# A change to a kernel

A Trainium2 kernel in raw Bass. Each change is traced through the code before it is run; then its result is given, and at the end why.

## The inputs

From the reference program:

~~~python
kernel_name = 'mk_xattn_ffn_d1_seqx_r4_ed9e60'
~~~

The reference program's inputs, by name, type and shape:

~~~text
x: float32 [2, 1024, 256]
ctx_1024: float32 [2, 154, 256]
L0_xattn_Wq: float32 [16, 256, 16]
L0_xattn_bq: float32 [16, 16]
L0_xattn_Wk: float32 [16, 256, 16]
L0_xattn_bk: float32 [16, 16]
L0_xattn_Wv: float32 [16, 256, 16]
L0_xattn_bv: float32 [16, 16]
L0_xattn_Wo: float32 [256, 256]
L0_xattn_bo: float32 [256]
L0_ffn_router_w: float32 [8, 256]
L0_ffn_w1: float32 [8, 1024, 256]
L0_ffn_w2: float32 [8, 256, 1024]
~~~

## The kernel

This version passes the check below. Parts that the changes do not touch are left out, as marked.

~~~python
import math
import numpy as np
import concourse.bass as bass
from concourse import mybir
from contextlib import ExitStack, nullcontext
B, S, D = 2, 1024, 256
KEYS = 154
HEADS, DK = 16, 16
E, HID = 8, 1024
TOK = B * S
P = 128
TILES = TOK // P
# ... lines 13 to 15 left out
GROUPS = HEADS // GH
QUADS = HEADS // 4
PAIRED = HEADS // 2
MACROS = TILES // 2
RING = 4
PAIR = 2 * P
PAIRS = (2 * TOK + E * (PAIR - 1)) // PAIR
SLOTS = 2 * PAIRS
ROW = D + 2
PICKS = 2 * TILES
# ... lines 26 to 30 left out
def xattn_moe_kernel(nc, x, ctxT, wq, bq, wk, bk, wv, bv, wo, bo, rwT, wexp,
                     ident, headmask, before, em8, count, tilecode, lane, out):
    fp32, f32r = mybir.dt.float32, mybir.dt.float32r
    bf16, fp16, i32 = mybir.dt.bfloat16, mybir.dt.float16, mybir.dt.int32
    ALU, ACT, AX = mybir.AluOpType, mybir.ActivationFunctionType, mybir.AxisListType
    rows = nc.dram_tensor("rows", [TOK + P, ROW], fp32).ap()
    qd = nc.dram_tensor("qd", [RING, 2, 32, PAIRED, PAIR], fp32).ap()
    md = nc.dram_tensor("md", [RING, 4 * PAIRED, PAIR], fp32).ap()
    with ExitStack() as ctx:
        def sb(name, shape, dt=fp32):
            return ctx.enter_context(nc.sbuf_tensor(name, shape, dt))
        def sem(name):
            return ctx.enter_context(nc.semaphore(name))
        id_sb = sb("id_sb", [P, P])
        mask_sb = sb("mask_sb", [P, GH])
        before_sb = sb("before_sb", [P, P])
        before_bf = sb("before_bf", [P, P], bf16)
        ones_bf = sb("ones_bf", [P, P], bf16)
        em8_sb = sb("em8_sb", [P, E])
        count_sb = sb("count_sb", [P, P])
        tilecode_sb = sb("tilecode_sb", [P, PICKS])
        lane_sb = sb("lane_sb", [P, 1])
# ... lines 53 to 61 left out
        XS = sb("XS", [P, TILES * D])
        xs = XS[:, :].rearrange("p (t d) -> p t d", t=TILES)
        LG = sb("LG", [P, TILES, E])
        HT = 2 * HJ * PAIR
        KBW = 2 * W1 + 4 * W2 + HT
        KB = sb("KB", [P, KBW], f32r)
        ws1 = KB[:, 0:2 * W1].rearrange("p (s w) -> p s w", s=2)
# ... lines 69 to 73 left out
        KS = kb_part(0, (B, PAIRED, 2 * KEYS), "b p k", b=B, p=PAIRED)
# ... lines 75 to 78 left out
        VP = sb("VP", [P, (B + 2) * 768 + 5 * 4 * P])
# ... lines 80 to 84 left out
        wraw1 = VP[:, 0:2 * W1].rearrange("p (e w) -> p e w", e=2)
# ... lines 86 to 94 left out
        KT = big[:, o2:o2 + GROUPS * B * KEYS].rearrange("p (g n) -> p g n", g=GROUPS)
# ... lines 96 to 111 left out
        OT = sb("OT", [P, GROUPS, PAIR])
        x1 = sb("x1", [P, 2, 2, D])
        st2 = sb("st2", [P, 2, 2, 6])
        mv2 = sb("mv2", [P, 2, 2, 4])
        xn2 = sb("xn2", [P, 2, 2, D])
# ... lines 117 to 147 stand in the diff
        tok_i = sb("tok_i", [P, SLOTS], i32)
# ... lines 149 to 154 stand in the diff
        t_split = sb("t_split", [1, PAIRS], i32)
        XG = big[:, WB:WB + 4 * ROW].rearrange("p (u c) -> p u c", u=4)
        xgT = sb("xgT", [P, 2, 2, KC, PAIR], f32r)
        wrow = sb("wrow", [P, 4, 2, 4])
        gtok = sb("gtok", [P, 4], i32)
# ... lines 160 to 168 left out
        ps_s = [ctx.enter_context(nc.psum_tensor(f"ps_s{u}", [P, 2, 512], fp32)) for u in range(2)]
# ... lines 170 to 175 stand in the diff
            return ps_a if m == 2 else ps_c
        ps_v = [ps_t[1], ps_t[0]]
        ld_k, ld_v, ld_q, ld_w, ld_c, ld_xa, ld_xb, ld_x0, ld_x1 = (sem(n) for n in
            ("ld_k", "ld_v", "ld_q", "ld_w", "ld_c", "ld_xa", "ld_xb", "ld_x0", "ld_x1"))
        zero_made, zero_stored, wts_made, wts_stored = (sem(n) for n in ("zero_made", "zero_stored", "wts_made", "wts_stored"))
        const_made, v_zeroed, kr_zeroed = (sem(n) for n in ("const_made", "v_zeroed", "kr_zeroed"))
# ... lines 182 to 198 left out
        bT_psum, rec_made, heads_made, hT_psum, OT_made = (sem(n) for n in
            ("bT_psum", "rec_made", "heads_made", "hT_psum", "OT_made"))
        xb_made, wo_psum, x1_made = sem("xb_made"), sem("wo_psum"), sem("x1_made")
        x1_stored = [sem(f"x1_stored{u}") for u in range(2)]
        xr_stored = [sem(f"xr_stored{u}") for u in range(2)]
# ... lines 204 to 212 stand in the diff
        xgT_psum, xgT_made, gtok_made, wr1, wrow_made = (sem(n) for n in
            ("xgT_psum", "xgT_made", "gtok_made", "wr1", "wrow_made"))
        up_psum, hid_made, hidT_lo, xgT_hi = (sem(n) for n in
            ("up_psum", "hid_made", "hidT_lo", "xgT_hi"))
        down_psum, low_made, ys_made, added = sem("down_psum"), sem("low_made"), sem("ys_made"), sem("added")
        dve_passed, pool_passed = sem("dve_passed"), sem("pool_passed")
        block = ctx.enter_context(nc.Block())
        def steps(step, last_steps=None):
            for m in range(0, MACROS if last_steps else MACROS + 2):
                step(m, lambda d: 0 <= m + d < MACROS)
            if last_steps:
                last_steps()
        def by_memory(m):
            return m // RING + int(m % RING > 0)
        LAST = MACROS - 1
        def value_bank(m, n):
            return (ps_s[n][:, 0, :] if m == LAST else (ps_a, ps_c)[n][:, :]).rearrange("p (q n) -> p q n", q=2)
        def tiles_of(t, m):
            return t[2 * m * P:(2 * m + 2) * P, :].rearrange("(i p) d -> p i d", p=P)
        PARTS1 = [slice(k * HID + h * (HID // 2), k * HID + (h + 1) * (HID // 2)) for h in range(2) for k in range(KC)]
        NP1 = len(PARTS1)
# ... lines 234 to 247 left out
        def table(t, s):
            return t[0:1, s:s + 1] if isinstance(s, int) else t[0:1, bass.ds(s, 1)]
# ... lines 250 to 257 left out
        def _(sp):
            sp.dma_start(ctx_sb, ctxT.rearrange("(c p) n -> p c n", p=P)).then_inc(ld_k, 16)
            sp.dma_start(wk_sb, wk.rearrange("(c p) n -> p c n", p=P)).then_inc(ld_k, 16)
            sp.dma_start(bk_sb[:, :], bk.rearrange("(g p) -> p g", p=P),
                         allow_slow_non_contiguous=True).then_inc(ld_k, 16)
# ... lines 263 to 273 left out
            def queries(m):
                u = m % RING
                if by_memory(m) > 1:
                    sp.wait_ge(qs_loaded[u], 32 * (by_memory(m) - 1))
                sp.wait_ge(q_lo_made, m + 1)
                for r in range(4):
                    sp.dma_start(qd[u, :, :, 2 * r:2 * r + 2, :].rearrange("s l g n -> l s g n"),
                                 Q2[32 * r:32 * r + 32, m % 2, :, :, :]).then_inc(qd_stored[u], 16)
            def maxima(m):
                u = m % RING
                if m >= RING:
# ... lines 285 to 306 stand in the diff
                if e:
                    sp.wait_ge(w1_loaded, 16 * e)
                sp.dma_start(wraw1[:, e % 2, :], wexp[e, :, 0:W1]).then_inc(w1_loaded, 16)
                if e >= 2:
                    sp.wait_ge(w2_lo, e - 1)
# ... lines 312 to 321 stand in the diff
            for e in range(2, E):
                load_expert(e)
        @block.gpsimd
        def _(pool):
            pool.memset(ones_bf[:, :], 1.0).then_inc(const_made, 1)
# ... lines 327 to 335 left out
            def wait_alone(s, n):
                pool.wait_ge(s, n)
                if not isinstance(n, int):
                    pool.sem_inc(pool_passed, 1)
# ... lines 340 to 397 left out
            def middle_keys(b):
                pool.wait_ge(km_hi, 2 * b + 2)
                for r in range(4):
                    if r:
                        pool.wait_ge(ks_mid, 4 * b + r)
# ... lines 403 to 408 stand in the diff
            rstd(0, mv1, var1_made, rstd1_made)
# ... lines 410 to 421 left out
            def step(m, has):
# ... lines 423 to 438 left out
                    low_queries(m + 4)
# ... lines 440 to 454 stand in the diff
                                        bass.IndirectOffsetOnAxis(gtok[:, n:n + 1], 0)).then_inc(xg_loaded[u % 2], 16)
# ... lines 456 to 470 stand in the diff
            for h in range(2):
# ... lines 472 to 491 left out
        def _(act):
# ... lines 493 to 595 left out
            def last_heads(i):
# ... lines 597 to 603 stand in the diff
                if i == 0:
# ... lines 605 to 612 stand in the diff
                    last_heads(i)
                for i in range(2):
                    last_xn2T(i)
            def step(m, has):
# ... lines 617 to 646 left out
                            high_keys(1, (j - 1) // 2)
# ... lines 648 to 657 stand in the diff
                act.wait_ge(w1_loaded, 16 * e + 16)
                for cols in PARTS1[2 * h:2 * h + 2]:
                    act.activation(ws1[:, 0, cols], raw(wraw1, e, cols), ACT.Copy).then_inc(w1_hi, 1)
            def split_w2(e, par):
                act.wait_ge(w2_loaded, 16 * e + 16)
                dst = ws2[:, par, 0, :] if isinstance(par, int) else ws2[:, bass.ds(par, 1), 0, :].squeeze(1)
# ... lines 664 to 669 stand in the diff
                for b in banks:
# ... lines 671 to 675 left out
                    act.activation(hid[:, b, :], ps_s[b // 2][:, b % 2, :], ACT.Gelu).then_inc(hid_made, 1)
            def scale_low(s, u, h):
                act.wait_ge(down_psum, 2 * s + h + 1)
                act.wait_ge(wrow_made, s + 1)
                if not isinstance(s, int) or s >= 1:
# ... lines 681 to 688 stand in the diff
            to_split = act.value_load(table(t_split, 0), min_val=0, max_val=E * E - 1)
# ... lines 690 to 709 left out
        def _(dve):
            def wait_alone(s, n):
                dve.wait_ge(s, n)
                if not isinstance(n, int):
                    dve.sem_inc(dve_passed, 1)
# ... lines 715 to 790 left out
            def maxima(m, n):
                i, k = n // 4, n % 4
                dve.wait_ge(s_psum, 8 * m + n + 1)
                dve.tensor_reduce(mx[:, i, :, 2 * k:2 * k + 2].rearrange("p a b -> p b a"),
                                  ps_s[n % 2][:, :, 0:2 * KEYS].rearrange("p b (h k) -> p b h k", h=2),
                                  AX.X, ALU.max).then_inc(mx_made, 1)
# ... lines 797 to 806 left out
            def normalise(m, i):
                dve.wait_ge(bT_psum, 2 * m + i + 1)
                turned = (ps_a, ps_c)[i][:, :].rearrange("p (h c) -> p h c", h=HEADS)
                dve.reciprocal(rec[:, i, :], turned[:, :, DK]).then_inc(rec_made, 1)
                dve.wait_ge(rec_made, 2 * m + i + 1)
                if m >= 1:
                    dve.wait_ge(hT_psum, m)
                dve.tensor_tensor(heads[:, i, :, :], turned[:, :, 0:DK],
                                  rec[:, i, :].unsqueeze(2).to_broadcast([P, HEADS, DK]), ALU.mult).then_inc(heads_made, 1)
            def add_residual(m, i):
                u = m % 2
                dve.wait_ge(wo_psum, 2 * m + i + 1)
                dve.wait_ge(xb_made, m + 1)
                if m >= 2:
                    dve.wait_ge(x1_stored[u], 16 * (m // 2))
                    dve.wait_ge(xn2_made, 2 * (m - 1))
                dve.tensor_tensor(x1[:, u, i, :], (ps_a, ps_c)[i][:, 0:D], xs[:, 2 * m + i, :], ALU.add).then_inc(x1_made, 1)
# ... lines 824 to 850 left out
            def last_statistics(i):
                u = LAST % 2
                dve.wait_ge(x1_made, 2 * LAST + i + 1)
                dve.bn_stats(st2[:, u, i, :], x1[:, u, i, :]).then_inc(st2_made, 1)
                dve.wait_ge(st2_made, 2 * LAST + i + 1)
                dve.bn_aggr(mv2[:, u, i, 0:2], st2[:, u, i, :]).then_inc(mv2_made, 1)
                dve.wait_ge(mv2_made, 2 * LAST + i + 1)
                dve.tensor_scalar(mv2[:, u, i, 2:3], mv2[:, u, i, 1:2], EPS, None, ALU.add).then_inc(var2_made, 1)
            def last_norm(i):
                u = LAST % 2
                dve.wait_ge(rstd2_made, LAST + i + 1)
                if i == 0:
                    dve.wait_ge(xn2_made, 2 * LAST)
                    dve.wait_ge(xr_stored[u], 16 * (LAST // 2))
# ... lines 865 to 885 stand in the diff
                        maxima(m + 2, n)
                if has(-2):
                    dve.wait_ge(lg_psum, m - 1)
                    dve.tensor_copy(LG[:, 2 * (m - 2):2 * (m - 2) + 2, :],
                                    ps_t[0][:, 0:2 * E].rearrange("p (i e) -> p i e", i=2)).then_inc(lg_made, 1)
# ... lines 891 to 896 stand in the diff
                    if has(2):
                        maxima(m + 2, n)
# ... lines 899 to 909 left out
                if has(-1):
# ... lines 911 to 934 stand in the diff
                                       r_st[0:1, :].unsqueeze(1).to_broadcast(wide), ALU.is_ge))
                then(dve.tensor_reduce(t_e[:, :], t_cmp[:, :, :], AX.X, ALU.add))
                then(dve.scalar_tensor_tensor(t_sum[:, :], t_e[:, 1:PAIRS + 1], float(E), t_e[:, 0:PAIRS],
# ... lines 938 to 940 left out
                then(dve.tensor_tensor(t_sum[:, :], t_e[:, 1:PAIRS + 1], t_e[:, 0:PAIRS], ALU.subtract))
                then(dve.scalar_tensor_tensor(t_new[:, 1:PAIRS + 1], t_e[:, 1:PAIRS + 1], -1.0, t_sum[:, :],
# ... lines 943 to 995 stand in the diff
                for n in range(2 * h, 2 * h + 2):
                    cols = PARTS1[n]
                    dve.wait_ge(w1_hi, NP1 * e + n + 1)
                    dve.tensor_tensor(ws1[:, 1, cols], raw(wraw1, e, cols), ws1[:, 0, cols].bitcast(fp32),
                                      ALU.subtract).then_inc(w1_lo, 1)
            def split_w2(e, par):
                dve.wait_ge(w2_hi, e + 1)
# ... lines 1003 to 1020 stand in the diff
                dve.wait_ge(xgT_psum, s + 1)
# ... lines 1022 to 1039 left out
            def low_part(s, u, banks):
                for b in banks:
                    js = slice(2 * b, 2 * b + 2)
                    dve.wait_ge(hid_made, 4 * s + b + 1)
# ... lines 1044 to 1049 stand in the diff
                low_part(0, 0, (2 * h, 2 * h + 1))
                with dve.If(to_split > 0):
# ... lines 1052 to 1077 left out
        def _(pe):
# ... lines 1079 to 1227 left out
            def router(m):
                pe.wait_ge(xn2T_made, m + 1)
                for i in range(2):
                    for c in range(KC):
# ... lines 1232 to 1237 stand in the diff
            q_product(0)
# ... lines 1239 to 1262 left out
            for n in range(5, 8):
# ... lines 1264 to 1269 stand in the diff
                xn2_transposes(LAST - 1)
                router(LAST - 1)
# ... lines 1272 to 1278 stand in the diff
                    wo_product(LAST, i)
                for i in range(2):
                    pe.wait_ge(xn2_made, 2 * LAST + i + 1)
# ... lines 1282 to 1293 left out
            def step(m, has):
# ... lines 1295 to 1346 left out
                if has(0):
                    for j in range(7, 10):
                        turned_scores(m, j)
                        if m == LAST and j == 8:
                            value_sums(m, 0)
# ... lines 1352 to 1372 stand in the diff
                    pe.wait_ge(xgT_made, s)
# ... lines 1374 to 1432 left out
def kernel(x, ctx_1024, L0_xattn_Wq, L0_xattn_bq, L0_xattn_Wk, L0_xattn_bk, L0_xattn_Wv, L0_xattn_bv,
# ... lines 1434 to 1465 left out
    for name, a in data.items():
        arrays[f"in_{name}"] = np.ascontiguousarray(a)
        args.append(nc.dram_tensor(f"in_{name}", a.shape, mybir.dt.from_np(a.dtype), kind="ExternalInput").ap())
# ... lines 1469 to 1472 left out
~~~

## The check

Each version is built for the chip and then run in the instruction-level simulator with its race detector on. The run must end, and the outputs must be finite and agree with the reference within bounds. A version can fail by a data race, a semaphore race, a deadlock, NaN or inf, wrong values, a read of memory that it has not written, or a refusal by the build. The simulator fills memory that was never written with NaN and refuses most reads of bytes that still belong to an earlier tile.

## Change 1, to the kernel above

~~~diff
--- before.py
+++ after.py
@@ -117,31 +117,40 @@
         xn2T = sb("xn2T", [P, KC, PAIR])
         zero = sb("zero", [P, ROW])
         wts = sb("wts", [P, TILES, 2])
-        r_a, r_b, r_o1, r_o2, r_ex = (sb(n, [P, TILES, E]) for n in ("r_a", "r_b", "r_o1", "r_o2", "r_ex"))
-        r_m1 = sb("r_m1", [P, TILES])
-        r_m2 = sb("r_m2", [P, TILES])
+        EARLY = TILES - 4
+        PORTIONS = (slice(0, EARLY), slice(EARLY, TILES))
+        r_a, r_b, r_ex, r_left = (sb(n, [P, TILES, E]) for n in ("r_a", "r_b", "r_ex", "r_left"))
+        r_o = sb("r_o", [P, 2, TILES, E])
+        r_m = sb("r_m", [P, 2, TILES])
         r_c = sb("r_c", [P, TILES])
         r_e2 = sb("r_e2", [P, TILES])
         r_s = sb("r_s", [P, TILES])
-        r_pick = sb("r_pick", [P, TILES + 1, E], bf16)
-        r_rank = sb("r_rank", [P, TILES + 1, E])
-        r_i = sb("r_i", [P, E], i32)
-        r_i2 = sb("r_i2", [P, E], i32)
-        r_n = sb("r_n", [P, E])
-        r_p = sb("r_p", [P, 2, 4 + E])
-        r_st = sb("r_st", [P, E])
-        r_base = sb("r_base", [P, E])
+        r_pick = [sb(f"r_pick{n}", [P, (EARLY, TILES - EARLY + 1)[n], E], bf16) for n in range(2)]
+        r_sum = sb("r_sum", [P, E])
+        r_sum_bf = sb("r_sum_bf", [P, E], bf16)
+        r_at = sb("r_at", [P, 2, TILES, E])
+        r_i = sb("r_i", [1, E], i32)
+        r_i2 = sb("r_i2", [1, E], i32)
+        r_n = sb("r_n", [1, E])
+        r_lower = sb("r_lower", [1, E, E])
+        r_l = sb("r_l", [1, E, E])
+        r_st = sb("r_st", [1, E])
         r_pos = sb("r_pos", [P, 2, TILES])
-        pos_i = sb("pos_i", [P, PICKS], i32)
-        slot_i = sb("slot_i", [P, PICKS], i32)
-        slot_f = sb("slot_f", [P, PICKS])
-        lane_f = sb("lane_f", [P, PICKS])
-        o0 = PICKS * P // 2
-        at_lane = XS[:, 0:o0].bitcast(fp16).rearrange("p (n l) -> p n l", n=PICKS)
-        at_slot, coded = (XS[:, o0 + n * PICKS * PAIRS:o0 + (n + 1) * PICKS * PAIRS].bitcast(fp16)
-                          .rearrange("p (n l) -> p n l", n=PICKS) for n in range(2))
+        pos_i = sb("pos_i", [P, 2, TILES], i32)
+        slot_i = sb("slot_i", [P, 2, TILES], i32)
+        slot_f = sb("slot_f", [P, 2, TILES])
+        lane_f = sb("lane_f", [P, 2, TILES])
+        ES = TOK // P
+        at_lane, coded = [], []
+        for part in PORTIONS:
+            n = part.stop - part.start
+            for kind, o0 in ((at_lane, part.start * D), (coded, part.start * D + n * P)):
+                kind.append(XS[:, o0:o0 + n * P].bitcast(fp16).rearrange("p (k t l) -> p k t l", k=2, t=n))
+        slot_1 = sb("slot_1", [P, 2, TILES, ES], fp16)
+        o_code = sb("o_code", [P, 2, TILES, E], fp16)
         lane_1 = sb("lane_1", [P, 2])
-        pick_code = sb("pick_code", [P, PICKS], fp16)
+        pick_code = sb("pick_code", [P, 2, TILES], fp16)
+        code_c = sb("code_c", [P, SLOTS + ES])
         t_k = sb("t_k", [P, SLOTS, 2])
         t_a = sb("t_a", [P, SLOTS])
         t_b = sb("t_b", [P, SLOTS])
@@ -149,6 +158,7 @@
         t_cmp = sb("t_cmp", [1, PAIRS + 1, E])
         t_e = sb("t_e", [1, PAIRS + 1])
         t_sum = sb("t_sum", [1, PAIRS])
+        t_start = sb("t_start", [1, E], i32)
         t_pair = sb("t_pair", [1, PAIRS], i32)
         t_new = sb("t_new", [1, PAIRS + 1])
         t_used = sb("t_used", [1, 1], i32)
@@ -170,6 +180,9 @@
         ps_t = [ctx.enter_context(nc.psum_tensor(f"ps_t{u}", [P, 512], fp32)) for u in range(2)]
         ps_a = ctx.enter_context(nc.psum_tensor("ps_a", [P, 512], fp32))
         ps_c = ctx.enter_context(nc.psum_tensor("ps_c", [P, 512], fp32))
+        rank_banks = (ps_s[0][:, 1, :], ps_s[1][:, 0, :])
+        codes = ps_s[1][:, 1, 0:E * ES]
+        last_heads_banks = (ps_s[0][:, 1, :], ps_s[0][:, 0, :])
         def turned_maxima(m):
             return (ps_a if m < 2 else ps_c)[0:4 * PAIRED, 0:PAIR]
         def query_bank(m):
@@ -204,9 +217,9 @@
         st2_made, mv2_made, var2_made, rstd2_made, xn2_made = (sem(n) for n in ("st2_made", "mv2_made", "var2_made", "rstd2_made", "xn2_made"))
         xn2T_psum, xn2T_made, lg_psum, lg_made = (sem(n) for n in ("xn2T_psum", "xn2T_made", "lg_psum", "lg_made"))
         r_step, r_shift, r_exp, pick_made, rank_psum = (sem(n) for n in ("r_step", "r_shift", "r_exp", "pick_made", "rank_psum"))
-        at_slot_made, at_lane_made, coded_made, codes_psum = (sem(n) for n in
-            ("at_slot_made", "at_lane_made", "coded_made", "codes_psum"))
+        at_lane_made, coded_made, codes_psum = (sem(n) for n in ("at_lane_made", "coded_made", "codes_psum"))
         lane_made, code_made, pairs_made = sem("lane_made"), sem("code_made"), sem("pairs_made")
+        code_zeroed, starts_made, code_moved = sem("code_zeroed"), sem("starts_made"), sem("code_moved")
         w1_loaded, w1_hi, w1_lo = sem("w1_loaded"), sem("w1_hi"), sem("w1_lo")
         w2_loaded, w2_hi, w2_lo = sem("w2_loaded"), sem("w2_hi"), sem("w2_lo")
         xg_loaded = [sem(f"xg_loaded{u}") for u in range(2)]
@@ -285,22 +298,6 @@
                     sp.wait_ge(nm_loaded[u], 16 * (m // RING))
                 sp.wait_ge(nmT_made, m + 1)
                 sp.dma_start(md[u, :, :], nmT[:, :]).then_inc(md_stored[u], 16)
-            queries(1)
-            queries(2)
-            maxima(0)
-            queries(3)
-            def step(m, has):
-                if has(1):
-                    maxima(m + 1)
-                if has(-2):
-                    sp.wait_ge(x1_made, 2 * (m - 1))
-                    sp.dma_start(tiles_of(out, m - 2), x1[:, m % 2, :, :]).then_inc(x1_stored[m % 2], 16)
-                    sp.wait_ge(xn2_made, 2 * (m - 1))
-                    sp.dma_start(tiles_of(rows, m - 2)[:, :, 0:D], xn2[:, m % 2, :, :]).then_inc(xr_stored[m % 2], 16)
-                if has(4):
-                    queries(m + 4)
-            steps(step)
-            sp.wait_ge(bT_psum, TILES)
             def load_expert(e):
                 if e >= 2:
                     sp.wait_ge(w1_lo, NP1 * (e - 1))
@@ -312,10 +309,28 @@
                 if e:
                     sp.wait_ge(w2_loaded, 16 * e)
                 sp.dma_start(wraw2[:, e % 2, :], wexp[e, :, W1:WB]).then_inc(w2_loaded, 16)
-            load_expert(0)
-            sp.wait_ge(wts_made, 1)
-            sp.dma_start(rows[0:TOK, D:D + 2].rearrange("(t p) c -> p t c", p=P), wts[:, :, :],
-                         allow_slow_non_contiguous=True).then_inc(wts_stored, 16)
+            queries(1)
+            queries(2)
+            maxima(0)
+            queries(3)
+            def step(m, has):
+                if has(1):
+                    maxima(m + 1)
+                if m == MACROS + 1:
+                    sp.wait_ge(bT_psum, TILES)
+                    load_expert(0)
+                if has(-2):
+                    sp.wait_ge(x1_made, 2 * (m - 1))
+                    sp.dma_start(tiles_of(out, m - 2), x1[:, m % 2, :, :]).then_inc(x1_stored[m % 2], 16)
+                    sp.wait_ge(xn2_made, 2 * (m - 1))
+                    sp.dma_start(tiles_of(rows, m - 2)[:, :, 0:D], xn2[:, m % 2, :, :]).then_inc(xr_stored[m % 2], 16)
+                if has(4):
+                    queries(m + 4)
+            steps(step)
+            for n, part in enumerate(PORTIONS):
+                sp.wait_ge(wts_made, n + 1)
+                sp.dma_start(rows[part.start * P:part.stop * P, D:D + 2].rearrange("(t p) c -> p t c", p=P),
+                             wts[:, part, :], allow_slow_non_contiguous=True).then_inc(wts_stored, 16)
             load_expert(1)
             for u in range(2):
                 sp.wait_ge(xg_loaded[u], 32)
@@ -403,6 +418,15 @@
                     pool.tensor_copy(KS[32:64, b, 2 * r:2 * r + 2, :].rearrange("p g k -> p (g k)"),
                                      KM[b][32 * r:32 * r + 32, 0, :, :, :].rearrange("p g a k -> p (g a k)")).then_inc(ks_mid, 1)
                 pool.wait_ge(ks_mid, 4 * b + 4)
+            def pick_codes():
+                pool.wait_ge(ld_c, 80)
+                pool.tensor_scalar(lane_1[:, 0:1], lane_sb[:, :], float(TOK + 1), None, ALU.add).then_inc(lane_made, 1)
+                pool.tensor_scalar(lane_1[:, 1:2], lane_sb[:, :], -1.0, -float(3 * TOK + 1), ALU.mult, ALU.add).then_inc(lane_made, 1)
+                pool.memset(code_c[:, :], 0.0).then_inc(code_zeroed, 1)
+                pool.wait_ge(lane_made, 2)
+                for k in range(2):
+                    pool.tensor_scalar(pick_code[:, k, :], tilecode_sb[:, k * TILES:(k + 1) * TILES],
+                                       float(P) * (1 - 2 * k), lane_1[:, k:k + 1], ALU.mult, ALU.add).then_inc(code_made, 1)
             def next_norm1(m):
                 rstd(m, mv1, var1_made, rstd1_made)
                 norm1(m)
@@ -440,15 +464,15 @@
                 if m == 0:
                     pool.wait_ge(q_lo_made, m + 5)
                     middle_keys(1)
+                if m == 4:
+                    pick_codes()
             steps(step)
-            pool.wait_ge(ld_c, 80)
-            pool.tensor_scalar(lane_1[:, 0:1], lane_sb[:, :], float(TOK + 1), None, ALU.add).then_inc(lane_made, 1)
-            pool.tensor_scalar(lane_1[:, 1:2], lane_sb[:, :], -1.0, -float(3 * TOK + 1), ALU.mult, ALU.add).then_inc(lane_made, 1)
-            pool.wait_ge(lane_made, 2)
-            for k in range(2):
-                picks = slice(k * TILES, (k + 1) * TILES)
-                pool.tensor_scalar(pick_code[:, picks], tilecode_sb[:, picks], float(P) * (1 - 2 * k),
-                                   lane_1[:, k:k + 1], ALU.mult, ALU.add).then_inc(code_made, 1)
+            def first_low_w1():
+                for n, cols in enumerate(PARTS1):
+                    pool.wait_ge(w1_hi, n + 1)
+                    pool.tensor_tensor(ws1[:, 1, cols], wraw1[:, 0, cols], ws1[:, 0, cols].bitcast(fp32),
+                                       ALU.subtract).then_inc(w1_lo, 1)
+            first_low_w1()
             def gather(u, h):
                 n = 2 * (u % 2) + h
                 pool.indirect_dma_start(XG[:, n, :], None, rows,
@@ -456,15 +480,15 @@
             pool.wait_ge(zero_stored, 32)
             for u in range(2):
                 pool.wait_ge(xr_stored[u], 16 * MACROS // 2)
-            pool.wait_ge(wts_stored, 16)
-            pool.wait_ge(gtok_made, 1)
+            pool.wait_ge(wts_stored, 32)
             for u in range(2):
+                pool.wait_ge(gtok_made, u + 1)
                 for h in range(2):
                     gather(u, h)
             for u in range(2):
                 pool.wait_ge(x1_stored[u], 16 * MACROS // 2)
             def left_by(s):
-                wait_alone(gtok_made, s + 2)
+                wait_alone(gtok_made, s + 3)
                 wait_alone(xgT_made, s + 1)
                 wait_alone(wrow_made, s + 1)
             left_by(0)
@@ -597,7 +621,7 @@
                 act.wait_ge(hT_psum, LAST + i + 1)
                 if i == 0:
                     act.wait_ge(wo_psum, 2 * LAST)
-                act.activation(OT[:, :, i * P:(i + 1) * P], ps_s[i][:, 1, 0:D].rearrange("p (g n) -> p g n", g=GROUPS),
+                act.activation(OT[:, :, i * P:(i + 1) * P], last_heads_banks[i][:, 0:D].rearrange("p (g n) -> p g n", g=GROUPS),
                                ACT.Copy).then_inc(OT_made, 1)
             def last_xn2T(i):
                 act.wait_ge(xn2T_psum, LAST + i + 1)
@@ -605,8 +629,14 @@
                     act.wait_ge(lg_psum, LAST)
                 act.activation(xn2T[:, :, i * P:(i + 1) * P], ps_t[i][:, 0:D].rearrange("p (c n) -> p c n", c=KC),
                                ACT.Copy).then_inc(xn2T_made, 1)
+            def shares(n):
+                act.wait_ge(r_shift, 2 * n + 1)
+                act.activation(r_ex[:, PORTIONS[n], :], r_a[:, PORTIONS[n], :], ACT.Exp).then_inc(r_exp, 1)
+                act.wait_ge(r_shift, 2 * n + 2)
+                act.activation(r_e2[:, PORTIONS[n]], r_s[:, PORTIONS[n]], ACT.Exp).then_inc(r_exp, 1)
             def last_steps():
                 evac_values(LAST, 0)
+                shares(0)
                 evac_values(LAST, 1)
                 evac_xn2T(LAST - 1)
                 for i in range(2):
@@ -648,10 +678,6 @@
                 if has(2):
                     evac_maxima(m + 2)
             steps(step, last_steps)
-            act.wait_ge(r_shift, 1)
-            act.activation(r_ex[:, :, :], r_a[:, :, :], ACT.Exp).then_inc(r_exp, 1)
-            act.wait_ge(r_shift, 2)
-            act.activation(r_e2[:, :], r_s[:, :], ACT.Exp).then_inc(r_exp, 1)
             def raw(w, e, cols):
                 return w[:, e % 2, cols] if isinstance(e, int) else w[:, bass.ds(e % 2, 1), cols].squeeze(1)
             def split_w1(e, h):
@@ -664,6 +690,7 @@
                 act.activation(dst, raw(wraw2, e, slice(0, W2)), ACT.Copy).then_inc(w2_hi, 1)
             for h in range(2):
                 split_w1(0, h)
+            shares(1)
             def gelu(s, u, banks):
                 if not isinstance(s, int) or s >= 2:
                     act.wait_ge(down_psum, 2 * (s - 1))
@@ -681,8 +708,18 @@
                     act.wait_ge(ys_made, 2 * s + h - 1)
                 act.activation(y_low[:, h, :], ps_t[h][:, D:2 * D], ACT.Copy,
                                scale=wrow[:, u, h, 3:4]).then_inc(low_made, 1)
-            act.wait_ge(wts_made, 1)
+            act.wait_ge(wts_made, 2)
             act.activation(r_e2[:, 0:1], lane_sb[:, :], ACT.Gelu)
+            act.wait_ge(code_zeroed, 1)
+            act.wait_ge(starts_made, 1)
+            starts = [act.value_load(table(t_start, e), min_val=0, max_val=SLOTS - 2) for e in range(E)]
+            act.wait_ge(codes_psum, 1)
+            act.wait_ge(gtok_made, 1)
+            for e in range(E):
+                if e:
+                    act.wait_ge(code_moved, e)
+                act.activation(code_c[:, bass.ds(starts[e], ES)], codes[:, e * ES:(e + 1) * ES],
+                               ACT.Copy).then_inc(code_moved, 1)
             split_w2(0, 0)
             act.wait_ge(pairs_made, 1)
             read_used(act)
@@ -865,21 +902,11 @@
                     dve.wait_ge(xn2T_psum, LAST - 1)
                 dve.tensor_scalar(xn2[:, u, i, :], x1[:, u, i, :], mv2[:, u, i, 0:1], mv2[:, u, i, 3:4],
                                   ALU.subtract, ALU.mult).then_inc(xn2_made, 1)
-            def last_steps():
-                for i in range(2):
-                    normalise(LAST, i)
-                dve.wait_ge(lg_psum, LAST)
-                dve.tensor_copy(LG[:, TILES - 4:TILES - 2, :],
-                                ps_t[0][:, 0:2 * E].rearrange("p (i e) -> p i e", i=2)).then_inc(lg_made, 1)
-                add_residual(LAST, 0)
-                last_statistics(0)
-                add_residual(LAST, 1)
-                last_norm(0)
-                last_statistics(1)
-                last_norm(1)
-                for i in range(2):
-                    dve.wait_ge(lg_psum, LAST + i + 1)
-                    dve.tensor_copy(LG[:, TILES - 2 + i, :], ps_t[i][:, 0:E]).then_inc(lg_made, 1)
+            done = [0]
+            def then(ins):
+                done[0] += 1
+                ins.then_inc(r_step, 1)
+                dve.wait_ge(r_step, done[0])
             def step(m, has):
                 if has(2):
                     for n in range(3):
@@ -891,6 +918,10 @@
                 if has(-1):
                     for i in range(2):
                         normalise(m - 1, i)
+                if m == LAST:
+                    ranked_consts()
+                    choose(0)
+                    early_sum()
                 for n in range(3, 5):
                     if m == 0:
                         masked_keys(1, n - 3)
@@ -911,24 +942,66 @@
                     for i in range(2):
                         add_residual(m - 1, i)
                     statistics2(m - 1)
-            steps(step, last_steps)
-            done = [0]
-            def then(ins):
-                done[0] += 1
-                ins.then_inc(r_step, 1)
-                dve.wait_ge(r_step, done[0])
-            wide = [P, TILES, E]
-            bc_t = lambda a: a.unsqueeze(2).to_broadcast(wide)
-            bc_e = lambda a: a.unsqueeze(1).to_broadcast(wide)
-            dve.wait_ge(lg_made, MACROS + 1)
-            dve.wait_ge(ld_c, 80)
-            then(dve.tensor_copy(before_bf[:, :], before_sb[:, :]))
-            def top(src, m, o):
-                then(dve.tensor_reduce(m, src, AX.X, ALU.max))
-                then(dve.tensor_tensor(r_b[:, :, :], src, bc_t(m), ALU.is_ge))
-                then(dve.tensor_tensor(r_b[:, :, :], r_b[:, :, :], bc_e(em8_sb[:, :]), ALU.mult))
-                then(dve.tensor_reduce(r_c[:, :], r_b[:, :, :], AX.X, ALU.min))
-                then(dve.tensor_tensor(o, bc_e(em8_sb[:, :]), bc_t(r_c[:, :]), ALU.is_equal))
+            def choose(n):
+                part = PORTIONS[n]
+                lg = LG[:, part, :]
+                wide = [P, part.stop - part.start, E]
+                bc_t = lambda a: a.unsqueeze(2).to_broadcast(wide)
+                bc_e = lambda a: a.unsqueeze(1).to_broadcast(wide)
+                def top(src, k):
+                    then(dve.tensor_reduce(r_m[:, k, part], src, AX.X, ALU.max))
+                    then(dve.tensor_tensor(r_b[:, part, :], src, bc_t(r_m[:, k, part]), ALU.is_ge))
+                    then(dve.tensor_tensor(r_b[:, part, :], r_b[:, part, :], bc_e(em8_sb[:, :]), ALU.mult))
+                    then(dve.tensor_reduce(r_c[:, part], r_b[:, part, :], AX.X, ALU.min))
+                    then(dve.tensor_tensor(r_o[:, k, part, :], bc_e(em8_sb[:, :]), bc_t(r_c[:, part]), ALU.is_equal))
+                dve.wait_ge(lg_made, (MACROS - 2, MACROS + 1)[n])
+                dve.wait_ge(ld_c, 80)
+                top(lg, 0)
+                dve.tensor_tensor(r_a[:, part, :], lg, bc_t(r_m[:, 0, part]), ALU.subtract).then_inc(r_shift, 1)
+                then(dve.scalar_tensor_tensor(r_left[:, part, :], r_o[:, 0, part, :], -3e38, lg, ALU.mult, ALU.add))
+                top(r_left[:, part, :], 1)
+                dve.tensor_tensor(r_s[:, part], r_m[:, 1, part], r_m[:, 0, part], ALU.subtract).then_inc(r_shift, 1)
+                dve.tensor_tensor(r_pick[n][:, 0:part.stop - part.start, :], r_o[:, 0, part, :], r_o[:, 1, part, :],
+                                  ALU.add).then_inc(pick_made, 1)
+            def weights(n):
+                part = PORTIONS[n]
+                dve.wait_ge(r_exp, 2 * n + 2)
+                then(dve.tensor_reduce(r_c[:, part], r_ex[:, part, :], AX.X, ALU.add))
+                then(dve.reciprocal(wts[:, part, 0], r_c[:, part]))
+                dve.tensor_tensor(wts[:, part, 1], r_e2[:, part], wts[:, part, 0], ALU.mult).then_inc(wts_made, 1)
+            def places(n):
+                part = PORTIONS[n]
+                size = part.stop - part.start
+                both = [P, 2, size, E]
+                dve.wait_ge(rank_psum, n + 1)
+                rank = rank_banks[n][:, 0:size * E].rearrange("p (t e) -> p t e", e=E)
+                then(dve.tensor_tensor(r_at[:, :, part, :], rank.unsqueeze(1).to_broadcast(both), r_o[:, :, part, :], ALU.mult))
+                then(dve.tensor_reduce(r_pos[:, :, part], r_at[:, :, part, :], AX.X, ALU.add))
+                then(dve.tensor_copy(pos_i[:, :, part], r_pos[:, :, part]))
+                then(dve.tensor_scalar(slot_i[:, :, part], pos_i[:, :, part], 7, None, ALU.logical_shift_right))
+                then(dve.tensor_scalar(slot_f[:, :, part], slot_i[:, :, part], 0.0, None, ALU.max))
+                then(dve.scalar_tensor_tensor(lane_f[:, :, part], slot_f[:, :, part], -float(P), r_pos[:, :, part],
+                                              ALU.mult, ALU.add))
+            def lanes_of(n, k):
+                part = PORTIONS[n]
+                wide = [P, part.stop - part.start, P]
+                dve.tensor_tensor(at_lane[n][:, k, :, :], count_sb[:, :].unsqueeze(1).to_broadcast(wide),
+                                  lane_f[:, k, part].unsqueeze(2).to_broadcast(wide), ALU.is_equal).then_inc(at_lane_made, 1)
+            def slots_of(n):
+                part = PORTIONS[n]
+                size = part.stop - part.start
+                dve.wait_ge(code_made, 2)
+                then(dve.tensor_tensor(o_code[:, :, part, :], r_o[:, :, part, :],
+                                       pick_code[:, :, part].unsqueeze(3).to_broadcast([P, 2, size, E]), ALU.mult))
+                then(dve.tensor_tensor(slot_1[:, :, part, :],
+                                       count_sb[:, 0:ES].unsqueeze(1).unsqueeze(1).to_broadcast([P, 2, size, ES]),
+                                       slot_f[:, :, part].unsqueeze(3).to_broadcast([P, 2, size, ES]), ALU.is_equal))
+            def codes_of(n, k):
+                part = PORTIONS[n]
+                wide = [P, part.stop - part.start, E, ES]
+                dve.tensor_tensor(coded[n][:, k, :, :].rearrange("p t (e s) -> p t e s", s=ES),
+                                  o_code[:, k, part, :].unsqueeze(3).to_broadcast(wide),
+                                  slot_1[:, k, part, :].unsqueeze(2).to_broadcast(wide), ALU.mult).then_inc(coded_made, 1)
             def first_tables():
                 wide = [1, PAIRS + 1, E]
                 then(dve.tensor_tensor(t_cmp[:, :, :], count_sb[0:1, 0:PAIRS + 1].unsqueeze(2).to_broadcast(wide),
@@ -943,53 +1016,74 @@
                                               ALU.add, ALU.mult))
                 then(dve.scalar_tensor_tensor(t_split[:, :], t_new[:, 0:PAIRS], float(E), t_new[:, 1:PAIRS + 1],
                                               ALU.mult, ALU.add))
-            top(LG[:, :, :], r_m1[:, :], r_o1[:, :, :])
-            dve.tensor_tensor(r_a[:, :, :], LG[:, :, :], bc_t(r_m1[:, :]), ALU.subtract).then_inc(r_shift, 1)
-            then(dve.scalar_tensor_tensor(r_rank[:, 0:TILES, :], r_o1[:, :, :], -3e38, LG[:, :, :], ALU.mult, ALU.add))
-            top(r_rank[:, 0:TILES, :], r_m2[:, :], r_o2[:, :, :])
-            dve.tensor_tensor(r_s[:, :], r_m2[:, :], r_m1[:, :], ALU.subtract).then_inc(r_shift, 1)
-            then(dve.memset(r_pick[:, TILES, :], 0.0))
-            dve.tensor_tensor(r_pick[:, 0:TILES, :], r_o1[:, :, :], r_o2[:, :, :], ALU.add).then_inc(pick_made, 1)
-            dve.wait_ge(r_exp, 2)
-            then(dve.tensor_reduce(r_c[:, :], r_ex[:, :, :], AX.X, ALU.add))
-            then(dve.reciprocal(wts[:, :, 0], r_c[:, :]))
-            dve.tensor_tensor(wts[:, :, 1], r_e2[:, :], wts[:, :, 0], ALU.mult).then_inc(wts_made, 1)
-            dve.wait_ge(rank_psum, 1)
-            then(dve.tensor_copy(r_rank[:, :, :], ps_a[:, 0:(TILES + 1) * E].rearrange("p (t e) -> p t e", e=E)))
-            then(dve.tensor_scalar(r_i[:, :], r_rank[:, TILES, :], float(PAIR - 1), None, ALU.add))
-            then(dve.tensor_scalar(r_i2[:, :], r_i[:, :], 8, None, ALU.logical_shift_right))
-            then(dve.tensor_scalar(r_n[:, :], r_i2[:, :], 1.0, None, ALU.max))
-            then(dve.memset(r_p[:, :, :], 0.0))
-            then(dve.tensor_copy(r_p[:, 0, 4:4 + E], r_n[:, :]))
-            for n, d in enumerate((1, 2, 4)):
-                then(dve.tensor_tensor(r_p[:, 1 - n % 2, 4:4 + E], r_p[:, n % 2, 4:4 + E],
-                                       r_p[:, n % 2, 4 - d:4 + E - d], ALU.add))
-            then(dve.tensor_tensor(r_st[:, :], r_p[:, 1, 4:4 + E], r_n[:, :], ALU.subtract))
-            then(dve.tensor_scalar(r_base[:, :], r_st[:, :], float(PAIR), None, ALU.mult))
-            then(dve.tensor_tensor(r_a[:, :, :], r_rank[:, 0:TILES, :], bc_e(r_base[:, :]), ALU.add))
-            for k, o in ((0, r_o1), (1, r_o2)):
-                then(dve.tensor_tensor(r_b[:, :, :], r_a[:, :, :], o[:, :, :], ALU.mult))
-                then(dve.tensor_reduce(r_pos[:, k, :], r_b[:, :, :], AX.X, ALU.add))
-            then(dve.tensor_copy(pos_i[:, :], r_pos[:, :, :].rearrange("p k t -> p (k t)")))
-            then(dve.tensor_scalar(slot_i[:, :], pos_i[:, :], 7, None, ALU.logical_shift_right))
-            then(dve.tensor_scalar(slot_f[:, :], slot_i[:, :], 0.0, None, ALU.max))
-            dve.tensor_tensor(at_slot[:, :, :], count_sb[:, 0:SLOTS].unsqueeze(1).to_broadcast([P, PICKS, SLOTS]),
-                              slot_f[:, :].unsqueeze(2).to_broadcast([P, PICKS, SLOTS]),
-                              ALU.is_equal).then_inc(at_slot_made, 1)
-            dve.wait_ge(code_made, 2)
-            dve.wait_ge(at_slot_made, 1)
-            dve.tensor_tensor(coded[:, :, :], at_slot[:, :, :],
-                              pick_code[:, :].unsqueeze(2).to_broadcast([P, PICKS, SLOTS]),
-                              ALU.mult).then_inc(coded_made, 1)
-            then(dve.scalar_tensor_tensor(lane_f[:, :], slot_f[:, :], -float(P),
-                                          r_pos[:, :, :].rearrange("p k t -> p (k t)"), ALU.mult, ALU.add))
-            for k in range(4):
-                picks = slice(8 * k, 8 * k + 8)
-                dve.tensor_tensor(at_lane[:, picks, :], count_sb[:, :].unsqueeze(1).to_broadcast([P, 8, P]),
-                                  lane_f[:, picks].unsqueeze(2).to_broadcast([P, 8, P]),
-                                  ALU.is_equal).then_inc(at_lane_made, 1)
+            def ranked_consts():
+                lower = [1, E, E]
+                dve.wait_ge(ld_c, 80)
+                then(dve.tensor_copy(before_bf[:, :], before_sb[:, :]))
+                then(dve.tensor_tensor(r_lower[:, :, :], count_sb[0:1, 0:E].unsqueeze(2).to_broadcast(lower),
+                                       count_sb[0:1, 0:E].unsqueeze(1).to_broadcast(lower), ALU.is_gt))
+                then(dve.memset(r_pick[1][:, TILES - EARLY, :], 0.0))
+            def early_sum():
+                dve.wait_ge(pick_made, 1)
+                then(dve.tensor_reduce(r_sum[:, :], r_pick[0][:, :, :].rearrange("p t e -> p e t"), AX.X, ALU.add))
+                then(dve.tensor_copy(r_sum_bf[:, :], r_sum[:, :]))
+            def starts():
+                then(dve.tensor_scalar(r_i[:, :], rank_banks[1][0:1, (TILES - EARLY) * E:(TILES - EARLY + 1) * E],
+                                       float(PAIR - 1), None, ALU.add))
+                then(dve.tensor_scalar(r_i2[:, :], r_i[:, :], 8, None, ALU.logical_shift_right))
+                then(dve.tensor_scalar(r_n[:, :], r_i2[:, :], 1.0, None, ALU.max))
+                then(dve.tensor_tensor(r_l[:, :, :], r_lower[:, :, :], r_n[:, :].unsqueeze(1).to_broadcast([1, E, E]), ALU.mult))
+                then(dve.tensor_reduce(r_st[:, :], r_l[:, :, :], AX.X, ALU.add))
+                dve.tensor_scalar(t_start[:, :], r_st[:, :], 2.0, None, ALU.mult).then_inc(starts_made, 1)
+            def last_steps():
+                places(0)
+                for k in range(2):
+                    lanes_of(0, k)
+                slots_of(0)
+                for i in range(2):
+                    normalise(LAST, i)
+                dve.wait_ge(lg_psum, LAST)
+                dve.tensor_copy(LG[:, TILES - 4:TILES - 2, :],
+                                ps_t[0][:, 0:2 * E].rearrange("p (i e) -> p i e", i=2)).then_inc(lg_made, 1)
+                codes_of(0, 0)
+                add_residual(LAST, 0)
+                last_statistics(0)
+                add_residual(LAST, 1)
+                last_norm(0)
+                last_statistics(1)
+                last_norm(1)
+                weights(0)
+                for i in range(2):
+                    dve.wait_ge(lg_psum, LAST + i + 1)
+                    dve.tensor_copy(LG[:, TILES - 2 + i, :], ps_t[i][:, 0:E]).then_inc(lg_made, 1)
+                    if i == 0:
+                        codes_of(0, 1)
+            steps(step, last_steps)
+            choose(1)
+            weights(1)
+            places(1)
+            for k in range(2):
+                lanes_of(1, k)
+            slots_of(1)
+            for k in range(2):
+                codes_of(1, k)
+            starts()
+            def decoded(code, cols):
+                then(dve.tensor_scalar(t_a[:, cols], code, -1.0, None, ALU.mult))
+                then(dve.tensor_tensor(t_a[:, cols], code, t_a[:, cols], ALU.max))
+                then(dve.tensor_scalar(t_b[:, cols], code, 0.0, lane_1[:, 0:1], ALU.is_equal, ALU.mult))
+            dve.wait_ge(codes_psum, 1)
+            decoded(codes[:, 0:2], slice(0, 2))
+            dve.scalar_tensor_tensor(gtok[:, 0:2], t_a[:, 0:2], -1.0, t_b[:, 0:2], ALU.add, ALU.add).then_inc(gtok_made, 1)
             first_tables()
-            dve.tensor_copy(t_used[:, :], r_p[0:1, 1, 3 + E:4 + E]).then_inc(pairs_made, 1)
+            dve.tensor_tensor(t_used[:, :], r_st[:, E - 1:E], r_n[:, E - 1:E], ALU.add).then_inc(pairs_made, 1)
+            dve.wait_ge(code_moved, E)
+            code = code_c[:, 0:SLOTS]
+            decoded(code, slice(0, SLOTS))
+            dve.scalar_tensor_tensor(gtok[:, 2:4], t_a[:, 2:4], -1.0, t_b[:, 2:4], ALU.add, ALU.add).then_inc(gtok_made, 1)
+            then(dve.scalar_tensor_tensor(tok_i[:, :], t_a[:, :], -1.0, t_b[:, :], ALU.add, ALU.add))
+            then(dve.tensor_scalar(t_k[:, :, 0], code, 0.0, None, ALU.is_gt))
+            then(dve.tensor_scalar(t_k[:, :, 1], code, 0.0, None, ALU.is_lt))
             def raw(w, e, cols):
                 return w[:, e % 2, cols] if isinstance(e, int) else w[:, bass.ds(e % 2, 1), cols].squeeze(1)
             def split_w1(e, h):
@@ -1003,18 +1097,6 @@
                 hi, lo = (ws2[:, par, k, :] if isinstance(par, int) else ws2[:, bass.ds(par, 1), k, :].squeeze(1)
                           for k in range(2))
                 dve.tensor_tensor(lo, raw(wraw2, e, slice(0, W2)), hi.bitcast(fp32), ALU.subtract).then_inc(w2_lo, 1)
-            dve.wait_ge(codes_psum, 1)
-            code = ps_a[:, 0:SLOTS]
-            then(dve.tensor_scalar(t_a[:, :], code, -1.0, None, ALU.mult))
-            then(dve.tensor_tensor(t_a[:, :], code, t_a[:, :], ALU.max))
-            then(dve.tensor_scalar(t_b[:, :], code, 0.0, lane_1[:, 0:1], ALU.is_equal, ALU.mult))
-            dve.scalar_tensor_tensor(gtok[:, :], t_a[:, 0:4], -1.0, t_b[:, 0:4], ALU.add, ALU.add).then_inc(gtok_made, 1)
-            then(dve.scalar_tensor_tensor(tok_i[:, :], t_a[:, :], -1.0, t_b[:, :], ALU.add, ALU.add))
-            then(dve.tensor_scalar(t_k[:, :, 0], code, 0.0, None, ALU.is_gt))
-            then(dve.tensor_scalar(t_k[:, :, 1], code, 0.0, None, ALU.is_lt))
-            for h in range(2):
-                split_w1(0, h)
-            split_w2(0, 0)
             def columns(a, s):
                 return a[:, 2 * s:2 * s + 2] if isinstance(s, int) else a[:, bass.ds(2 * s, 2)]
             def take_rows(s, u, more):
@@ -1044,6 +1126,8 @@
                     dve.tensor_tensor(hidT[u % 2][:, 1, js, :], hid[:, b, :].rearrange("p (j n) -> p j n", j=2),
                                       hidT[u % 2][:, 0, js, :].bitcast(fp32), ALU.subtract).then_inc(hidT_lo, 1)
             take_rows(0, 0, True)
+            split_w2(0, 0)
+            dve.wait_ge(w1_lo, NP1)
             read_used(dve)
             to_split = dve.value_load(table(t_split, 0), min_val=0, max_val=E * E - 1)
             for h in range(2):
@@ -1232,6 +1316,31 @@
                         last = mm(ps_t[0][:, i * E:(i + 1) * E], xn2T[:, c, i * P:(i + 1) * P], rw_sb[:, c, :],
                                   start=c == 0, stop=c == KC - 1)
                 last.then_inc(lg_psum, 1)
+            def ranks(n):
+                size = PORTIONS[n].stop - PORTIONS[n].start
+                picks = r_pick[n]
+                pe.wait_ge(pick_made, n + 1)
+                pe.wait_ge(const_made, 2)
+                total = size + n
+                cols = rank_banks[n][:, 0:total * E].rearrange("p (t e) -> p t e", e=E)
+                mm(cols, before_bf[:, :], picks[:, :, :], start=True, stop=True)
+                if n:
+                    mm(cols, ones_bf[:, :], r_sum_bf[:, :].unsqueeze(1).to_broadcast([P, total, E]),
+                       start=False, stop=True, skip_group_check=True)
+                for t in range(total - 1):
+                    last = mm(cols[:, t + 1:total, :], ones_bf[:, :],
+                              picks[:, t:t + 1, :].to_broadcast([P, total - 1 - t, E]),
+                              start=False, stop=True, skip_group_check=True)
+                last.then_inc(rank_psum, 1)
+            def codes_by_expert(n, k):
+                size = PORTIONS[n].stop - PORTIONS[n].start
+                pe.wait_ge(at_lane_made, 2 * n + k + 1)
+                pe.wait_ge(coded_made, 2 * n + k + 1)
+                for t in range(size):
+                    last = mm(codes, at_lane[n][:, k, t, :], coded[n][:, k, t, :],
+                              start=n + k + t == 0, stop=n + k == 2 and t == size - 1, skip_group_check=True)
+                if n + k == 2:
+                    last.then_inc(codes_psum, 1)
             pe.wait_ge(ld_id, 16)
             xn_transposes(0)
             pe.wait_ge(ld_q, 16)
@@ -1264,6 +1373,7 @@
                 scores(1, n)
             maxima_transposes(1)
             def last_steps():
+                ranks(0)
                 value_sums(LAST, 1)
                 for i in range(2):
                     back_transposes(LAST, i)
@@ -1272,7 +1382,7 @@
                 for i in range(2):
                     pe.wait_ge(heads_made, 2 * LAST + i + 1)
                     for g in range(GROUPS):
-                        last = pe.transpose(ps_s[i][:, 1, g * P:(g + 1) * P],
+                        last = pe.transpose(last_heads_banks[i][:, g * P:(g + 1) * P],
                                             heads[:, i, g * GH:(g + 1) * GH, :].rearrange("p h c -> p (h c)"), id_sb[:, :])
                     last.then_inc(hT_psum, 1)
                 for i in range(2):
@@ -1352,21 +1462,11 @@
                 if has(2):
                     maxima_transposes(m + 2)
             steps(step, last_steps)
-            pe.wait_ge(pick_made, 1)
-            pe.wait_ge(const_made, 2)
-            cols = ps_a[:, 0:(TILES + 1) * E].rearrange("p (t e) -> p t e", e=E)
-            mm(cols, before_bf[:, :], r_pick[:, :, :], start=True, stop=True)
-            for t in range(TILES):
-                last = mm(cols[:, t + 1:TILES + 1, :], ones_bf[:, :],
-                          r_pick[:, t:t + 1, :].to_broadcast([P, TILES - t, E]),
-                          start=False, stop=True, skip_group_check=True)
-            last.then_inc(rank_psum, 1)
-            pe.wait_ge(coded_made, 1)
-            for n in range(PICKS):
-                if n % 8 == 0:
-                    pe.wait_ge(at_lane_made, n // 8 + 1)
-                last = mm(ps_a[:, 0:SLOTS], at_lane[:, n, :], coded[:, n, :], start=n == 0, stop=n == PICKS - 1)
-            last.then_inc(codes_psum, 1)
+            for k in range(2):
+                codes_by_expert(0, k)
+            ranks(1)
+            for k in range(2):
+                codes_by_expert(1, k)
             def row_transposes(s, u):
                 pe.wait_ge(xg_loaded[u % 2], 32 * (s // 2) + 32)
                 if not isinstance(s, int) or s >= 1:
~~~

### Trace

1. The diff in order, constants first: TILES=16, MACROS=8, LAST=7, PAIRS=23, SLOTS=46, EARLY=12, ES=16.
- Declarations: router scratch is split into tiles 0..11 and 12..15. `at_lane` and `coded` alias XS. New: `code_c`, `slot_1`, `o_code`, `t_start`.
- PSUM names: ranks in ps_s[0][:,1] and ps_s[1][:,0], codes in ps_s[1][:,1], last heads in ps_s[0][:,1] and ps_s[0][:,0].
- Semaphores: `code_zeroed`, `starts_made`, `code_moved` added; `at_slot_made` gone.
- SP: expert 0 loads at m=9; two weight stores.
- Pool: `pick_codes` at m=4, `first_low_w1`, gathers wait `gtok_made` u+1, `left_by` waits s+3.
- ACT: `shares(n)`, eight offset loads, eight copies.
- DVE: choose/places/codes in portions, starts, decode, w1 low part removed.
- PE: `ranks(n)`, `codes_by_expert`.

2. XS aliases. Portion 0: `at_lane[0]` takes fp32 columns 0:1536, that is 3072 fp16 = 2·12·128; `coded[0]` takes 1536:3072. Tiles 0..11 end at 12·256=3072. Portion 1: 3072:3584 and 3584:4096, each 2·4·128 fp16. Could portion 0 destroy residual input? Its first write is in `last_steps`; `add_residual(LAST)` reads tiles 14 and 15, from 3584. Portion 1 is written after both of those adds on DVE. `add_residual(6)` has waited `xb_made` 7, after Pool's work on the earlier tiles. No overlap.

3. Is portion 0 ready at m=7? `lg_made` gets one increment at each step m=2..7, six in all, and `choose(0)` waits MACROS-2=6. The copy for macro 5 (tiles 10, 11) stands before it. Portion 1 waits 9: six, one for macro 6, two for the last macro. Right count.

4. Rank matmuls. n=0: total 12, 96 columns, start=True over all of them, then t=0..10 add to `cols[:, t+1:12]`. n=1: total 5; `picks` has five rows, row 4 zeroed by `memset(r_pick[1][:, TILES - EARLY, :])` at index 4. The broadcast of `r_sum_bf` adds the early count to all five, then t=0..3. Row 4 is the total over all 16 tiles. `r_sum` holds at most 12 per partition, exact in bf16. The `then` waits finish `r_sum_bf`, `before_bf` and the memset before `pick_made` 2. `const_made` 2 covers `ones_bf`. Every writer precedes.

5. Bank ps_s[0][:,1]: ranks(0) follows `pick_made` 1, which DVE gives after its last maxima for LAST. `places(0)` reads the bank; the i=0 head transposes overwrite it only after `heads_made`, which DVE gives later. i=1 goes into ps_s[0][:,0], where value sums stood; the back transposes behind `heads_made` need `evac_values` first. ACT reads one bank while PE writes the other. The banks of `turned_scores` are left out, so no fault can be shown there.

6. Does ranks(1) destroy the open codes group? The Trainium skill's PSUM page says that a starting matmul clears written bits over its 2 KiB bank and the quadrants written. ranks(1) starts in ps_s[1][:,0]; codes accumulate in ps_s[1][:,1]. Start is true only at n+k+t=0. DVE reads of ps_s[1][:,0] in `places(1)` and `starts()` run beside PE writes in the other bank. The group survives and no bank collides.

7. Semaphore counts for codes: `lanes_of` gives 1,2 then 3,4; `codes_of` gives (0,0)=1, (0,1)=2, (1,0)=3, (1,1)=4. PE waits 2n+k+1 on both. `code_made` 2 precedes `o_code`. The 3-free-dimension patterns fit tensor_tensor's three-dimensional layout.

8. Values. A token picks an expert once, so rank ≤ 2047, slot ≤ 15 < ES; column e·16+slot. `r_lower[i][j]` is i>j, so `r_st` is the exclusive prefix of pairs and `t_start` is twice that. Expert e's 16 columns land at start_e; the next expert overwrites the zero tail. Largest start 44 gives end 60 ≤ 62. ACT waits `code_moved` e before each overlapping copy, and `code_zeroed` before the first. Columns past the last copy are Pool's zeros. Codes are one nonzero term each, as fp16 integers to 2048 in magnitude. The compact list is right.

9. Can ACT and DVE read the codes bank together? DVE decodes `codes[:, 0:2]` and then increments `gtok_made` to 1; ACT waits `gtok_made` 1 and `codes_psum` 1. DVE then uses only `code_c`, after `code_moved` 8. Expert 0 has at least one pair, so slots 0 and 1 are its own. Up matmuls wait `xgT_made`, given by DVE after `code_moved` 8, hence after ACT's reads. Ordered both ways.

10. Gathers: u=0 waits `gtok_made` 1, u=1 waits 2; take_rows adds one each, so s+3 matches. `wts_stored` 32 is the full count of both stores, and no intermediate value is used.

11. w1 low for expert 0: Pool waits `w1_hi` 1..4 and increments `w1_lo` to 4. Do DVE increments mix with them? DVE waits `w1_lo` NP1=4 before the loops where its own `split_w1` runs, so no value can be met two ways. Operands are in SBUF, legal for Pool. SP reloads `wraw1` slot 0 only after `w1_lo` 4.

12. Deadlock question: DVE `weights(1)` waits `r_exp` 4, given by ACT after `split_w1(0)`, which waits `w1_loaded` 16. SP issues that load at m=9 after `bT_psum` 16 and macro 6's stores, none of which needs portion 1. Pool's low part needs only `w1_hi`. `shares(0)` waits `r_shift` 2, given in DVE's step 7. PE ranks(0) needs only `pick_made` 1. No cycle.

13. The earlier load precedes SP's waits on `x1_made` 16 and `xn2_made` 16. `wraw1` lies in VP, whose values are finished by `bT_psum` 16. The place of `wraw2` is left out. `split_w2(0, 0)` on DVE after `take_rows(0, 0, True)` depends on ACT's `w2_hi`, which ACT gives before needing `pairs_made`; harmless.

14. Space: growth is about 3 KiB per partition; the total cannot be formed. Exp shares: `r_a` and `r_ex` portions are disjoint, so ACT's exp and DVE's later portion never touch.

15. No fault follows from the printed lines. The riskiest new access is the chain of overlapping ACT writes into `code_c` at loaded offsets, fed from a bank DVE also reads; `act.wait_ge(gtok_made, 1)` and `act.wait_ge(code_moved, e)` close it. Remaining doubt lies in hidden aliases under the earlier load. The forecast is a pass.

Verdict before the run: it passes the check (chance of passing: 76 in 100).

### Result

The version passed the check. It also gave the right result on a Trainium2 chip.

## Why change 1 passed

A near version failed with a semaphore race:

~~~text
SemaphoreRace: DVE (I-4204) increments semaphore 210:w1_lo from 4 to 5 and is not ordered after SP (I-170)'s wait for it >= 4, which can be met by Pool (I-419) (incremented it to 3), Pool (I-421) (incremented it to 4) and also by Pool (I-419) (incremented it to 3) and this update: on hardware the wait may pass after either.
~~~

From that version to this one:

~~~diff
--- before.py
+++ after.py
@@ -1128,4 +1128,5 @@
             take_rows(0, 0, True)
             split_w2(0, 0)
+            dve.wait_ge(w1_lo, NP1)
             read_used(dve)
             to_split = dve.value_load(table(t_split, 0), min_val=0, max_val=E * E - 1)
~~~

The easiest place to break was `w1_lo`, which now has two producers. `first_low_w1` on Pool gives the first four increments, and the `split_w1` on DVE gives the later ones. SP's `load_expert(2)` waits `w1_lo` at `NP1 * (e - 1)`, which is 4, before it loads over the `wraw1` half that expert 0 used.

The line that keeps this right is `dve.wait_ge(w1_lo, NP1)`, after `split_w2(0, 0)`. DVE cannot add its own increment until Pool's four are in, so only Pool's can bring the count to 4.

The near version lacks exactly that line. Its message says that SP's wait (I-170) can be met by Pool's I-419 and I-421, or by I-419 and DVE's I-4204: three Pool increments and one from DVE. The load could then start while Pool's fourth subtraction still reads `wraw1[:, 0, cols]`. That consequence is inferred and was not run. The deciding rule behind the message is this: an increment that can stand in for another in meeting a wait must be ordered after that wait or after the increments that the wait counts. The wait in the printed code supplies the order through Pool's fourth increment.

The version passed the check and gave the right result on a chip.

The trace in hindsight. The forecast was right. Step 11 decided it: it asked whether Pool's and DVE's increments of `w1_lo` mix and closed it with DVE's wait for NP1=4, the same line the near version lacks.

Step 12 is false in "PE ranks(0) needs only `pick_made` 1": `ranks` also has `pe.wait_ge(const_made, 2)`. The conclusion of no cycle held.

Step 15 ranked the `code_c` copies as the riskiest access; the near version broke at `w1_lo` instead.

Steps resting partly on left-out lines include 2 (where `xb_made` is given), 4 (second `const_made`), 5 (`turned_scores` banks), 8 (`tilecode` values behind the 2048 bound), 9 and 10 (the rest of `take_rows`), 12 (what `bT_psum` 16 and macro 6's stores need), 13 (place of `wraw2`, and VP's other readers). The pass settles the doubt over the early load and the space total for this version.

To carry over. When part of a semaphore's increments moves to another engine, check for each wait on it whether the other producer's later increment could supply the count early, and find the wait that holds that producer back.
